# A change to a kernel

A Trainium2 kernel in Tile for eight cores. Each change is traced through the code before it is run; then its result is given, and at the end why.

## The inputs

From the reference program:

~~~python
kernel_name = 'mk_pixart_resid_d1_seqx_r4_7ef65d'
~~~

The reference program's inputs, by name, type and shape, before any split over the cores:

~~~text
x: bfloat16 [16, 128, 256]
ctx_1024: bfloat16 [16, 128, 256]
cond_1024: bfloat16 [16, 256]
L0_xcond_ln1_w: bfloat16 [256]
L0_xcond_ln1_b: bfloat16 [256]
L0_xcond_ln2_w: bfloat16 [256]
L0_xcond_ln2_b: bfloat16 [256]
L0_xcond_Wq: bfloat16 [1024, 256]
L0_xcond_Wkv: bfloat16 [2048, 256]
L0_xcond_Wo: bfloat16 [256, 1024]
L0_ffn_router_DE: bfloat16 [256, 8]
L0_ffn_w1_eDF: bfloat16 [8, 256, 704]
L0_ffn_w3_eDF: bfloat16 [8, 256, 704]
L0_ffn_w2_eFD: bfloat16 [8, 704, 256]
L0_ffn_ws1_DF: bfloat16 [256, 704]
L0_ffn_ws3_DF: bfloat16 [256, 704]
L0_ffn_ws2_FD: bfloat16 [704, 256]
~~~

## The kernel

This version passes the check below.

~~~python
import numpy as np
import ml_dtypes
import concourse.bass as bass
import concourse.tile as tile
from concourse import mybir
from concourse.libnrt import PhysicalAddress, get_dma_mask_from_physical, logical_to_physical_core_id
F32 = mybir.dt.float32
F16 = mybir.dt.float16
BF = mybir.dt.bfloat16
U32 = mybir.dt.uint32
I32 = mybir.dt.int32
ALU = mybir.AluOpType
ACT = mybir.ActivationFunctionType
AX = mybir.AxisListType
PSUM = bass.MemoryType.PSUM
ET = mybir.EngineType
B3 = ("core_a", "core_b", "hbm")
NF = 6
FT = 704 - 5 * 128
CAP = 64
def input_shard_spec():
    return {
        "x": (B3, None, None),
        "ctx_1024": (B3, None, None),
        "cond_1024": (B3, None),
    }
def kernel(tc: tile.TileContext, ins: dict, outs: list) -> None:
    nc = tc.nc
    x, ctx, cond = ins["x"], ins["ctx_1024"], ins["cond_1024"]
    out = outs[0]
    eye = np.eye(128, dtype=np.float32)
    ltri = np.triu(np.ones((128, 128), np.float32), 1)
    cb_np = np.concatenate([eye, ltri, np.ones((128, 128), np.float32), np.tile(np.arange(8) * CAP, (128, 1))], 1)
    cb_d = nc.inline_tensor(cb_np.astype(ml_dtypes.bfloat16), name="cb")
    cf_d = nc.inline_tensor(np.concatenate([eye, np.tile(np.arange(8, dtype=np.float32), (128, 1))], 1), name="cf")
    ci_d = nc.inline_tensor(np.tile(np.arange(8 * CAP), (128, 1)).astype(np.float16), name="ci")
    with (
        tc.tile_pool(name="w", bufs=1) as wp,
        tc.tile_pool(name="sb", bufs=2) as sb,
        tc.tile_pool(name="s3", bufs=4) as s3,
        tc.tile_pool(name="pb", bufs=4, space=PSUM) as pb,
    ):
        xin = wp.tile([128, 2, 256], BF, name="xin")
        cin = wp.tile([128, 2, 256], BF, name="cin")
        cb = wp.tile([128, 392], BF, name="cb_s")
        cf = wp.tile([128, 136], F32, name="cf_s")
        ci = wp.tile([128, 8 * CAP], F16, name="ci_s")
        pvr = wp.tile([6, 256], BF, name="pvr")
        wqT = wp.tile([128, 2, 1024], BF, name="wqT")
        wkvT = wp.tile([128, 2, 2048], BF, name="wkvT")
        wo = wp.tile([128, 2, 1024], BF, name="wo")
        rt = wp.tile([128, 2, 8], BF, name="rt")
        every = [wp.tile([128, 8, 256], BF, name=f"every{b}") for b in range(2)]
        res = [wp.tile([128, 256], BF, name=f"res{b}") for b in range(2)]
        nc.scalar.dma_start(out=xin[:], in_=x[:, :, :].rearrange("b p d -> p b d"))
        wq_d, wkv_d = ins["L0_xcond_Wq"], ins["L0_xcond_Wkv"]
        for d in range(2):
            nc.sync.dma_start_transpose(out=wqT[:, d, :], in_=wq_d[:, d * 128 : d * 128 + 128])
        nc.scalar.dma_start(out=cb[:], in_=cb_d[:, :])
        for i, n in enumerate(["ln2_w", "ln2_b", "ln1_w", "ln1_b"]):
            nc.gpsimd.dma_start(out=pvr[i : i + 1, :], in_=ins["L0_xcond_" + n][:].rearrange("(o d) -> o d", o=1))
        nc.scalar.dma_start(out=cin[:], in_=ctx[:, :, :].rearrange("b p d -> p b d"))
        nc.scalar.dma_start(out=pvr[4:6, :], in_=cond[:, :])
        for g in range(2):
            for d in range(2):
                nc.sync.dma_start_transpose(out=wkvT[:, d, g * 1024 : g * 1024 + 1024], in_=wkv_d[g * 1024 : g * 1024 + 1024, d * 128 : d * 128 + 128])
        nc.sync.dma_start(out=cf[:], in_=cf_d[:, :])
        nc.sync.dma_start(out=ci[:], in_=ci_d[:, :])
        nc.gpsimd.dma_start(out=rt[:], in_=ins["L0_ffn_router_DE"][:, :].rearrange("(t p) e -> p t e", p=128))
        nc.sync.dma_start(out=wo[:], in_=ins["L0_xcond_Wo"][:, :].rearrange("(t p) e -> p t e", p=128))
        identb, ltb, onesb, e64 = cb[:, 0:128], cb[:, 128:256], cb[:, 256:384], cb[:, 384:392]
        identf, iota8 = cf[:, 0:128], cf[:, 128:136]
        vv = nc.vector
        wu = wp.tile([128, 128], BF, name="wu")
        vv.memset(wu[:], 0.0)
        mhalf = wp.tile([128, 2], F32, name="mhalf")
        vv.memset(mhalf[:], -0.5)
        va = wp.tile([128, 4, 16, 65], BF, name="va")
        vv.memset(va[:, :, :, 64:65], 1.0)
        W1, W3, W2 = {}, {}, {}
        for e in [8, 0, 1, 2, 3, 4, 5, 6, 7]:
            w1 = wp.tile([128, 2, 768], BF, name=f"w1_{e}")
            w3 = wp.tile([128, 2, 768], BF, name=f"w3_{e}")
            w2 = wp.tile([128, NF, 256], BF, name=f"w2_{e}")
            if e < 8:
                s1, s3_, s2 = ins["L0_ffn_w1_eDF"][e], ins["L0_ffn_w3_eDF"][e], ins["L0_ffn_w2_eFD"][e]
            else:
                s1, s3_, s2 = ins["L0_ffn_ws1_DF"][:, :], ins["L0_ffn_ws3_DF"][:, :], ins["L0_ffn_ws2_FD"][:, :]
            vv.memset(w1[:, :, 704:768], 0.0)
            vv.memset(w3[:, :, 704:768], 0.0)
            vv.memset(w2[64:128, 5, :], 0.0)
            nc.sync.dma_start(out=w1[:, :, 0:704], in_=s1.rearrange("(t p) f -> p t f", p=128))
            nc.sync.dma_start(out=w3[:, :, 0:704], in_=s3_.rearrange("(t p) f -> p t f", p=128))
            nc.sync.dma_start(out=w2[:, 0:5, :], in_=s2[0:640, :].rearrange("(t p) d -> p t d", p=128))
            nc.sync.dma_start(out=w2[0:FT, 5, :], in_=s2[640:704, :])
            W1[e], W3[e], W2[e] = w1, w3, w2
        rtf = wp.tile([128, 2, 8], F32, name="rtf")
        lnf = wp.tile([128, 2, 6], F32, name="lnf")
        lsc = wp.tile([128, 2, 2], F32, name="lsc")
        lbi = wp.tile([128, 2, 2], F32, name="lbi")
        woT = wp.tile([128, 8, 256], BF, name="woT")
        kvT = [wp.tile([128, 2, 256], BF, name=f"kvT{b}") for b in range(2)]
        qT = [wp.tile([128, 8, 128], BF, name=f"qT{b}") for b in range(2)]
        kT = [wp.tile([128, 8, 256], BF, name=f"kT{b}") for b in range(2)]
        x2 = [wp.tile([128, 256], F32, name=f"x2_{b}") for b in range(2)]
        xn = [wp.tile([128, 256], BF, name=f"xn{b}") for b in range(2)]
        xnT = [wp.tile([128, 2, 128], BF, name=f"xnT{b}") for b in range(2)]
        mask = [wp.tile([128, 8], BF, name=f"mask{b}") for b in range(2)]
        Dg = [wp.tile([128, 8 * CAP], BF, name=f"Dg{b}") for b in range(2)]
        DT = [wp.tile([128, 4, 128], BF, name=f"DT{b}") for b in range(2)]
        on = [wp.tile([128, 16, 64], BF, name=f"on{b}") for b in range(2)]
        rcs = wp.tile([128, 32], F32, name="rcs")
        okc = wp.tile([128, 3], BF, name="okc")
        vcopy, acopy = vv.tensor_copy, nc.scalar.copy
        wue = wp.tile([128, 1], BF, name="wue")
        def transp(dst3, srcs, eng):
            p = pb.tile([128, 8, 128], BF, tag="pb", name="tp")
            for i, s in enumerate(srcs):
                nc.tensor.transpose(p[:, i, :], s, identb)
            eng(dst3, p[:, 0 : len(srcs), :])
        def rstd(mv, mul, add):
            t = s3.tile([128, 1], F32, name="rst")
            r = s3.tile([128, 1], F32, name="r")
            vv.tensor_scalar(t[:], mv[:, 1:2], mul, add, ALU.mult, ALU.add)
            nc.gpsimd.tensor_tensor(r[:], t[:], mhalf[:, 0:1], ALU.pow)
            return r
        def ln_stat(b, j):
            src = (cin, xin)[j]
            st = s3.tile([128, 6], F32, name="st")
            mv = s3.tile([128, 2], F32, name="mv")
            vv.bn_stats(st[:], src[:, b, :])
            vv.bn_aggr(mv[:], st[:])
            r = rstd(mv, *((1.0, 1e-5), (1.0 + 1e-5, 1e-10))[j])
            return b, j, src, mv, r
        def ln_norm(z):
            b, j, src, mv, r = z
            n = s3.tile([128, 256], BF, name="n")
            vv.tensor_scalar(n[:], src[:, b, :], mv[:, 0:1], r[:], ALU.subtract, ALU.mult)
            return b, j, n
        def ln_T(z, engs="va"):
            b, j, n = z
            p = pb.tile([128, 2, 128], BF, tag="pb", name="tpk")
            for d in range(2):
                nc.tensor.transpose(p[:, d, :], n[:, d * 128 : d * 128 + 128], identb)
            for d in range(2):
                sc = lnf[:, d, 2:3] if j == 0 else lsc[:, b, d : d + 1]
                bi = lnf[:, d, 3:4] if j == 0 else lbi[:, b, d : d + 1]
                dst = kvT[b][:, d, j * 128 : j * 128 + 128]
                if engs[d] == "v":
                    vv.tensor_scalar(dst, p[:, d, :], sc, bi, ALU.mult, ALU.add)
                else:
                    nc.scalar.activation(dst, p[:, d, :], ACT.Identity, bias=bi, scale=sc)
        def proj_q(b, u, eng):
            p = pb.tile([128, 4, 128], F32, tag="pb", name="pq")
            for i in range(4):
                t = u * 4 + i
                for d in range(2):
                    nc.tensor.matmul(p[:, i, :], wqT[:, d, t * 128 : t * 128 + 128], kvT[b][:, d, 128:256], start=d == 0, stop=d == 1)
            eng(qT[b][:, u * 4 : u * 4 + 4, :], p[:])
        def proj_k(b, u, eng):
            p = pb.tile([128, 2, 256], F32, tag="pb", name="pk")
            for i in range(2):
                t = u * 2 + i
                for d in range(2):
                    nc.tensor.matmul(p[:, i, :], wkvT[:, d, t * 128 : t * 128 + 128], kvT[b][:, d, :], start=d == 0, stop=d == 1)
            eng(kT[b][:, u * 2 : u * 2 + 2, :], p[:])
        def proj_v(b, j, g, eng):
            p = pb.tile([128, 512], F32, tag="pb", name="pv_")
            for d in range(2):
                nc.tensor.matmul(p[:], kvT[b][:, d, j * 128 : j * 128 + 128], wkvT[:, d, 1024 + g * 512 : 1536 + g * 512], start=d == 0, stop=d == 1)
            eng(va[:, b * 2 + j, g * 8 : g * 8 + 8, 0:64], p[:].rearrange("p (h f) -> p h f", f=64))
        pa_cm = tc.tile_pool(name="pa", bufs=2, space=PSUM)
        pa = pa_cm.__enter__()
        PTs = {}
        def S(b, g):
            ps = pa.tile([128, 2, 2, 2, 128], F32, tag="pa", name="ps")
            for i in range(2):
                t = g * 2 + i
                for kt in range(2):
                    for par in range(2):
                        rows = slice(par * 64, par * 64 + 64)
                        nc.tensor.matmul(ps[:, par, i, kt, :], kT[b][rows, t, kt * 128 : kt * 128 + 128], qT[b][rows, t, :], start=True, stop=True)
            PT = s3.tile([128, 2, 2, 2, 128], BF, tag="PT", name="PT")
            nc.scalar.activation(PT[:], ps[:], ACT.Exp, scale=0.125)
            PTs[b, g] = PT
        def AV(b, g):
            PT = PTs.pop((b, g))
            po = pb.tile([128, 4, 65], F32, tag="pb", name="po")
            for h in range(4):
                for kt in range(2):
                    nc.tensor.matmul(po[:, h, :], PT[:, h % 2, h // 2, kt, :], va[:, b * 2 + kt, g * 4 + h, :], start=kt == 0, stop=kt == 1)
            rc = rcs[:, b * 16 + g * 4 : b * 16 + g * 4 + 4].unsqueeze(2)
            vv.reciprocal(rc, po[:, :, 64:65])
            vv.tensor_tensor(on[b][:, g * 4 : g * 4 + 4, :], po[:, :, 0:64], rc.broadcast_to([128, 4, 64]), ALU.mult)
        ots = {}
        def on_T(b, half):
            if half == 0:
                ots[b] = sb.tile([128, 8, 128], BF, tag="ot", name="ot")
            onf = on[b][:].rearrange("p h f -> p (h f)")
            transp(ots[b][:, half * 4 : half * 4 + 4, :], [onf[:, t * 128 : t * 128 + 128] for t in range(half * 4, half * 4 + 4)], vcopy)
        xfs = {}
        def postA1(b):
            ot = ots[b]
            pw = pb.tile([128, 256], F32, tag="pb", name="pw")
            for t in range(8):
                nc.tensor.matmul(pw[:], ot[:, t, :], woT[:, t, :], start=t == 0, stop=t == 7)
            vv.tensor_tensor(x2[b][:], pw[:], xin[:, b, :], ALU.add)
            st = s3.tile([128, 6], F32, name="st")
            vv.bn_stats(st[:], x2[b][:])
            mv = s3.tile([128, 2], F32, name="mv")
            vv.bn_aggr(mv[:], st[:])
            xfs[b] = mv, rstd(mv, 1.0, 1e-5)
        def postA2(b):
            mv, r = xfs[b]
            xf = sb.tile([128, 256], F32, tag="xf", name="xf")
            vv.tensor_scalar(xf[:], x2[b][:], mv[:, 0:1], r[:, 0:1], ALU.subtract, ALU.mult)
            nc.gpsimd.tensor_copy(xn[b][:], xf[:])
            xfs[b] = xf
        xfTs = {}
        def postB(b):
            xf = xfs[b]
            xfT = sb.tile([128, 2, 128], F32, tag="xfT", name="xfT")
            p = pb.tile([128, 2, 128], F32, tag="pb", name="tpf")
            for d in range(2):
                nc.tensor.transpose(p[:, d, :], xf[:, d * 128 : d * 128 + 128], identf)
            vv.tensor_copy(xfT[:], p[:])
            nc.scalar.copy(xnT[b][:], p[:])
            xfTs[b] = xfT
        ixs, gts = {}, {}
        def postC(b):
            xfT = xfTs[b]
            pr = pb.tile([128, 8], F32, tag="pb", name="pr")
            for d in range(2):
                nc.tensor.matmul(pr[:], xfT[:, d, :], rtf[:, d, :], start=d == 0, stop=d == 1)
            m8 = sb.tile([128, 8], F32, name="m8")
            vv.max(m8[:], pr[:])
            ix = sb.tile([128, 8], U32, name="ix")
            vv.max_index(ix[:], m8[:], pr[:])
            ixf = sb.tile([128, 1], F32, name="ixf")
            vv.tensor_copy(ixf[:], ix[:, 0:1])
            vv.tensor_scalar(mask[b][:], iota8, ixf[:], None, ALU.is_equal)
            th = sb.tile([128, 1], F32, name="th")
            nc.scalar.activation(th[:], m8[:, 0:1], ACT.Tanh, scale=0.5)
            gt = sb.tile([128, 1], F32, name="gt")
            vv.tensor_scalar(gt[:], th[:], 0.5, 0.5, ALU.mult, ALU.add)
            ixs[b], gts[b] = ixf, gt
        def postD(b):
            pc = pb.tile([128, 8], F32, tag="pb", name="pc")
            nc.tensor.matmul(pc[:], onesb[0:1, :], e64[0:1, :], start=True, stop=False)
            if b == 1:
                nc.tensor.matmul(pc[:], onesb, mask[0][:], start=False, stop=False)
            nc.tensor.matmul(pc[:], ltb, mask[b][:], start=False, stop=True)
            junk = sb.tile([128, 8], F32, name="junk")
            slot = sb.tile([128, 1], F32, name="slot")
            vv.scalar_tensor_tensor(junk[:], pc[:], 1.0, mask[b][:], ALU.mult, ALU.mult, accum_out=slot[:])
            vv.tensor_scalar(Dg[b][:], ci[:], slot[:], gts[b][:], ALU.is_equal, ALU.mult)
            pos = sb.tile([128, 1], F32, name="pos")
            vv.scalar_tensor_tensor(pos[:], ixs[b][:], -float(CAP), slot[:], ALU.mult, ALU.add)
            vv.tensor_scalar(okc[:, 1 + b : 2 + b], pos[:], float(CAP), None, ALU.is_lt)
        def postE(b):
            p = pb.tile([128, 4, 128], BF, tag="pb", name="tpd")
            for q in range(4):
                nc.tensor.transpose(p[:, q, :], Dg[b][:, q * 128 : q * 128 + 128], identb)
            vv.tensor_scalar(DT[b][:], p[:], 0.0, None, ALU.is_gt)
        hss = [wp.tile([128, NF, 128], BF, name=f"hss{b}") for b in range(2)]
        def up(e, rhs, c0, k, n, dst):
            p1 = pc_.tile([128, 512], F32, tag="h", name="p1")
            p3 = pc_.tile([128, 512], F32, tag="h", name="p3")
            for p, W in ((p1, W1[e]), (p3, W3[e])):
                for c in range(c0, c0 + k):
                    for d in range(2):
                        nc.tensor.matmul(p[:, (c - c0) * n : (c - c0 + 1) * n], W[:, d, c * 128 : c * 128 + 128], rhs(d), start=d == 0, stop=d == 1)
            s = s3.tile([128, 512], BF, tag="s", name="s")
            nc.scalar.activation(s[:, 0 : k * n], p1[:, 0 : k * n], ACT.Silu)
            return lambda: vv.tensor_tensor(dst, s[:, 0 : k * n], p3[:, 0 : k * n], ALU.mult)
        def h_shared(b, c0, k):
            return up(8, lambda d: xnT[b][:, d, :], c0, k, 128, hss[b][:, c0 : c0 + k, :].rearrange("p c t -> p (c t)"))
        started = set()
        def w2_shared(b, c0=0, c1=NF):
            for c in range(c0, c1):
                nc.tensor.matmul(acc[b][:], hss[b][:, c, :], W2[8][:, c, :], start=b not in started, stop=False)
                started.add(b)
        hts = {}
        def h_exp(e):
            hts[e] = s3.tile([128, NF, CAP], BF, name="hTr")
            return up(e, lambda d: xgT[d][:, e * CAP : e * CAP + CAP], 0, NF, CAP, hts[e][:].rearrange("p c t -> p (c t)"))
        ops = {}
        def w2_exp(e):
            q, i = e // 2, e % 2
            if i == 0:
                ops[q] = pb.tile([128, 2, 128], F32, tag="pb", name="oT")
            for d in range(2):
                for c in range(NF):
                    nc.tensor.matmul(ops[q][:, d, i * CAP : i * CAP + CAP], W2[e][:, c, d * 128 : d * 128 + 128], hts[e][:, c, :], start=c == 0, stop=c == NF - 1)
        def oT_copy(q):
            oTs = sb.tile([128, 2, 128], BF, tag="oTs", name="oTs")
            vcopy(oTs[:], ops[q][:])
            ops[q] = oTs
        def scat(q):
            oTs = ops[q]
            p = pb.tile([128, 2, 128], BF, tag="pb", name="otp")
            for d in range(2):
                nc.tensor.transpose(p[:, d, :], oTs[:, d, :], identb)
            o = sb.tile([128, 256], BF, tag="o", name="o")
            vcopy(o[:], p[:].rearrange("p d t -> p (d t)"))
            ops[q] = o
        def scat2(q, bs=(0, 1)):
            for b in bs:
                nc.tensor.matmul(acc[b][:], DT[b][:, q, :], ops[q][:], start=b not in started, stop=q == 3)
                started.add(b)
        with tc.manual_schedule(engines={ET.PE, ET.Activation, ET.DVE, ET.Pool}):
            pwu = pb.tile([128, 128], F32, tag="pb", name="pwu")
            for i in range(42):
                nc.tensor.matmul(pwu[:], wu[:], wu[:], start=True, stop=True)
            nc.scalar.activation(wue[:], pwu[:, 0:1], ACT.Exp)
            zx0 = ln_stat(0, 1)
            zc0 = ln_stat(0, 0)
            nx0 = ln_norm(zx0)
            pvp = pb.tile([128, 2, 6], BF, tag="pb", name="pvp")
            for d in range(2):
                nc.tensor.transpose(pvp[:, d, :], pvr[:, d * 128 : d * 128 + 128], identb[0:6, 0:6])
            vcopy(lnf[:], pvp[:])
            vv.scalar_tensor_tensor(lsc[:, 0, :], lnf[:, :, 4], 1.0, lnf[:, :, 0], ALU.add, ALU.mult)
            vv.scalar_tensor_tensor(lbi[:, 0, :], lnf[:, :, 4], 1.0, lnf[:, :, 1], ALU.add, ALU.mult)
            vv.scalar_tensor_tensor(lsc[:, 1, :], lnf[:, :, 5], 1.0, lnf[:, :, 0], ALU.add, ALU.mult)
            vv.scalar_tensor_tensor(lbi[:, 1, :], lnf[:, :, 5], 1.0, lnf[:, :, 1], ALU.add, ALU.mult)
            vv.tensor_add(lbi[:, 0, :], lbi[:, 0, :], lnf[:, :, 4])
            vv.tensor_add(lbi[:, 1, :], lbi[:, 1, :], lnf[:, :, 5])
            ln_T(nx0)
            nc0 = ln_norm(zc0)
            ln_T(nc0)
            zx1 = ln_stat(1, 1)
            proj_q(0, 0, acopy)
            zc1 = ln_stat(1, 0)
            proj_k(0, 0, vcopy)
            proj_k(0, 1, vcopy)
            proj_q(0, 1, acopy)
            nx1 = ln_norm(zx1)
            S(0, 0)
            proj_k(0, 2, vcopy)
            ln_T(nx1, "vv")
            nc1 = ln_norm(zc1)
            S(0, 1)
            proj_k(0, 3, vcopy)
            ln_T(nc1, "vv")
            proj_v(0, 0, 0, acopy)
            S(0, 2)
            proj_v(0, 1, 0, vcopy)
            proj_v(0, 0, 1, acopy)
            S(0, 3)
            AV(0, 0)
            proj_v(0, 1, 1, vcopy)
            proj_q(1, 0, acopy)
            AV(0, 1)
            proj_k(1, 0, vcopy)
            AV(0, 2)
            transp(woT[:, :, 0:128], [wo[:, 0, t * 128 : t * 128 + 128] for t in range(8)], acopy)
            on_T(0, 0)
            AV(0, 3)
            proj_k(1, 1, vcopy)
            proj_q(1, 1, acopy)
            S(1, 0)
            transp(woT[:, :, 128:256], [wo[:, 1, t * 128 : t * 128 + 128] for t in range(8)], vcopy)
            vcopy(rtf[:], rt[:])
            on_T(0, 1)
            proj_k(1, 2, acopy)
            S(1, 1)
            proj_k(1, 3, vcopy)
            postA1(0)
            proj_v(1, 0, 0, acopy)
            S(1, 2)
            proj_v(1, 1, 0, vcopy)
            AV(1, 0)
            S(1, 3)
            proj_v(1, 0, 1, acopy)
            postA2(0)
            AV(1, 1)
            proj_v(1, 1, 1, vcopy)
            postB(0)
            AV(1, 2)
            on_T(1, 0)
            postC(0)
            AV(1, 3)
            postD(0)
            pa_cm.__exit__(None, None, None)
            pc_cm = tc.tile_pool(name="pc", bufs=4, space=PSUM)
            pc_ = pc_cm.__enter__()
            m1 = h_shared(0, 0, 4)
            postE(0)
            on_T(1, 1)
            m1()
            postA1(1)
            acc = [pb.tile([128, 256], F32, tag="pb", name=f"acc{b}") for b in range(2)]
            m = h_shared(0, 4, 2)
            xgT = [wp.tile([128, 8 * CAP], BF, name=f"xgT{d}") for d in range(2)]
            pg = [pc_.tile([128, 512], F32, tag="h", name=f"pg{d}") for d in range(2)]
            def gather(b):
                for d in range(2):
                    nc.tensor.matmul(pg[d][:], xn[b][:, d * 128 : d * 128 + 128], Dg[b][:], start=b == 0, stop=b == 1)
            m()
            postA2(1)
            w2_shared(0)
            postB(1)
            gather(0)
            postC(1)
            m1 = h_shared(1, 0, 4)
            postD(1)
            gather(1)
            for c0, c1 in ((0, 128), (128, 512)):
                vcopy(xgT[0][:, c0:c1], pg[0][:, c0:c1])
                acopy(xgT[1][:, c0:c1], pg[1][:, c0:c1])
            postE(1)
            m1()
            m = h_shared(1, 4, 2)
            m()
            gd = sb.tile([128, 32], F32, name="gd")
            gcnt = sb.tile([128, 1], F32, name="gcnt")
            vv.tensor_scalar(gd[:], rcs[:], 1e-25, None, ALU.is_ge)
            gj = sb.tile([128, 32], F32, name="gj")
            vv.scalar_tensor_tensor(gj[:], rcs[:], 1e25, gd[:], ALU.is_le, ALU.mult, accum_out=gcnt[:])
            vcopy(okc[:, 0:1], gcnt[:])
            pk_ = pb.tile([128, 3], F32, tag="pb", name="pk_")
            nc.tensor.matmul(pk_[:], onesb, okc[:], start=True, stop=True)
            tot = sb.tile([128, 1], F32, name="tot")
            vv.tensor_reduce(tot[:], pk_[:], axis=AX.X, op=ALU.add)
            bad = wp.tile([128, 1], I32, name="bad")
            vv.tensor_scalar(bad[:], tot[:], 4352.0, None, ALU.not_equal)
            for q in range(4):
                a, b = 2 * q, 2 * q + 1
                m = h_exp(a)
                if q > 1:
                    scat2(q - 2)
                if q:
                    w2_exp(a - 1)
                m()
                if q:
                    oT_copy(q - 1)
                m = h_exp(b)
                w2_exp(a)
                m()
                if q:
                    scat(q - 1)
            scat2(2)
            w2_shared(1, 0, 3)
            w2_exp(7)
            oT_copy(3)
            w2_shared(1, 3, 6)
            scat(3)
            scat2(3)
            for b in range(2):
                nc.gpsimd.memset(every[b][:], 0.0)
            for b in range(2):
                vv.tensor_tensor(res[b][:], acc[b][:], x2[b][:], ALU.add)
        bv = nc.values_load(bad[0:1, 0:1], min_val=0, max_val=1, skip_runtime_bounds_check_because="is_not_equal writes 0 or 1")
        with tc.If(bv, preferred_fallthrough_block=False):
            fallback(tc, sb, s3, pc_, pb, xin, qT, kT, va, woT, rtf, iota8, identb, identf, mhalf, W1, W3, W2, x2, xn, xnT, on, res)
        pc_cm.__exit__(None, None, None)
        with tc.collective(replica_groups=[list(range(8))], shared_outs=[every[0][:], every[1][:]], sems=2) as cc:
            for arm in tc.SwitchCoreId([ET.Pool], n=128):
                rank = arm.logical % 8
                root = logical_to_physical_core_id(arm.logical - rank, arm.node_id_4)
                pa_ = PhysicalAddress.from_phys(root, node_id=arm.node_id_4)
                if rank:
                    for b in range(2):
                        cc.remote_dma(
                            every[b][:, rank, :], res[b][:], remote_sem=cc.sems[b], pid=pa_.pnc, routing_id=pa_.rid,
                            dma_engine_mask=get_dma_mask_from_physical(int(arm), root),
                        )
                else:
                    n = 0
                    for r in range(1, 8):
                        src = logical_to_physical_core_id(arm.logical + r, arm.node_id_4)
                        n += bin(get_dma_mask_from_physical(src, root)).count("1")
                    cc.wait_entry_barrier(synchronizes=[every[0][:], every[1][:]])
                    for b in range(2):
                        cc.wait_inc(cc.sems[b], n, acquire=[every[b][:]])
        dst = out[:, :, :].rearrange("(r b) p d -> p r b d", b=2)
        for b in range(2):
            nc.scalar.dma_start(out=dst[:, 0, b, :], in_=res[b][:])
        nc.sync.dma_start(out=dst[:, 1:8, 0, :], in_=every[0][:, 1:8, :])
        nc.scalar.dma_start(out=dst[:, 1:8, 1, :], in_=every[1][:, 1:8, :])
def fallback(tc, sb, s3, pc_, pb, xin, qT, kT, va, woT, rtf, iota8, identb, identf, mhalf, W1, W3, W2, x2, xn, xnT, on, res):
    nc = tc.nc
    vv = nc.vector
    gm = [sb.tile([128, 8], F32, name=f"f_gm{b}") for b in range(2)]
    for b in range(2):
        for g in range(4):
            ps = [pc_.tile([128, 2, 256], F32, tag="h", name=f"f_ps{par}") for par in range(2)]
            for i in range(2):
                for par in range(2):
                    t = g * 2 + i
                    rows = slice(par * 64, par * 64 + 64)
                    nc.tensor.matmul(ps[par][:, i, :], qT[b][rows, t, :], kT[b][rows, t, :], start=True, stop=True)
            nm = sb.tile([128, 2, 2], F32, name="f_nm")
            for par in range(2):
                vv.tensor_reduce(nm[:, par, :], ps[par][:], axis=AX.X, op=ALU.max)
            nm2 = sb.tile([128, 2, 2], F32, name="f_nm2")
            vv.tensor_scalar(nm2[:], nm[:], -0.125, None, ALU.mult)
            P = s3.tile([128, 4, 256], BF, tag="PT", name="f_P")
            for i in range(2):
                for par in range(2):
                    nc.scalar.activation(P[:, i * 2 + par, :], ps[par][:, i, :], ACT.Exp, bias=nm2[:, par, i : i + 1], scale=0.125)
            pt = pb.tile([128, 8, 128], BF, tag="pb", name="f_pt")
            for h in range(4):
                for kt in range(2):
                    nc.tensor.transpose(pt[:, h * 2 + kt, :], P[:, h, kt * 128 : kt * 128 + 128], identb)
            PT = s3.tile([128, 8, 128], BF, tag="PT", name="f_PT")
            vv.tensor_copy(PT[:], pt[:])
            po = pb.tile([128, 4, 65], F32, tag="pb", name="f_po")
            for h in range(4):
                for kt in range(2):
                    nc.tensor.matmul(po[:, h, :], PT[:, h * 2 + kt, :], va[:, b * 2 + kt, g * 4 + h, :], start=kt == 0, stop=kt == 1)
            rc = sb.tile([128, 4, 1], F32, name="f_rc")
            vv.reciprocal(rc[:], po[:, :, 64:65])
            vv.tensor_tensor(on[b][:, g * 4 : g * 4 + 4, :], po[:, :, 0:64], rc[:].broadcast_to([128, 4, 64]), ALU.mult)
        onf = on[b][:].rearrange("p h f -> p (h f)")
        p = pb.tile([128, 8, 128], BF, tag="pb", name="f_tp")
        for t in range(8):
            nc.tensor.transpose(p[:, t, :], onf[:, t * 128 : t * 128 + 128], identb)
        ot = sb.tile([128, 8, 128], BF, tag="ot", name="f_ot")
        vv.tensor_copy(ot[:], p[:])
        pw = pb.tile([128, 256], F32, tag="pb", name="f_pw")
        for t in range(8):
            nc.tensor.matmul(pw[:], ot[:, t, :], woT[:, t, :], start=t == 0, stop=t == 7)
        vv.tensor_tensor(x2[b][:], pw[:], xin[:, b, :], ALU.add)
        st = sb.tile([128, 6], F32, name="f_st")
        vv.bn_stats(st[:], x2[b][:])
        mv = sb.tile([128, 2], F32, name="f_mv")
        vv.bn_aggr(mv[:], st[:])
        t_ = sb.tile([128, 1], F32, name="f_t")
        r = sb.tile([128, 1], F32, name="f_r")
        vv.tensor_scalar(t_[:], mv[:, 1:2], 1e-5, None, ALU.add)
        nc.gpsimd.tensor_tensor(r[:], t_[:], mhalf[:, 0:1], ALU.pow)
        xf = sb.tile([128, 256], F32, tag="xf", name="f_xf")
        vv.tensor_scalar(xf[:], x2[b][:], mv[:, 0:1], r[:], ALU.subtract, ALU.mult)
        vv.tensor_copy(xn[b][:], xf[:])
        p = pb.tile([128, 2, 128], F32, tag="pb", name="f_tpf")
        for d in range(2):
            nc.tensor.transpose(p[:, d, :], xf[:, d * 128 : d * 128 + 128], identf)
        xfT = sb.tile([128, 2, 128], F32, tag="xfT", name="f_xfT")
        vv.tensor_copy(xfT[:], p[:])
        vv.tensor_copy(xnT[b][:], p[:])
        pr = pb.tile([128, 8], F32, tag="pb", name="f_pr")
        for d in range(2):
            nc.tensor.matmul(pr[:], xfT[:, d, :], rtf[:, d, :], start=d == 0, stop=d == 1)
        m8 = sb.tile([128, 8], F32, name="f_m8")
        vv.max(m8[:], pr[:])
        ix = sb.tile([128, 8], U32, name="f_ix")
        vv.max_index(ix[:], m8[:], pr[:])
        ixf = sb.tile([128, 1], F32, name="f_ixf")
        vv.tensor_copy(ixf[:], ix[:, 0:1])
        th = sb.tile([128, 1], F32, name="f_th")
        nc.scalar.activation(th[:], m8[:, 0:1], ACT.Tanh, scale=0.5)
        gt = sb.tile([128, 1], F32, name="f_gt")
        vv.tensor_scalar(gt[:], th[:], 0.5, 0.5, ALU.mult, ALU.add)
        vv.tensor_scalar(gm[b][:], iota8, ixf[:], gt[:], ALU.is_equal, ALU.mult)
    for e in [8] + list(range(8)):
        for b in range(2):
            if e == 8:
                xg = xnT[b]
            else:
                g_ = sb.tile([128, 256], BF, tag="o", name="f_g")
                vv.tensor_scalar(g_[:], xn[b][:], gm[b][:, e : e + 1], None, ALU.mult)
                p = pb.tile([128, 2, 128], BF, tag="pb", name="f_tpg")
                for d in range(2):
                    nc.tensor.transpose(p[:, d, :], g_[:, d * 128 : d * 128 + 128], identb)
                xg = sb.tile([128, 2, 128], BF, tag="oTs", name="f_xg")
                vv.tensor_copy(xg[:], p[:])
            hT = sb.tile([128, NF, 128], BF, tag="hTs", name="f_hT")
            for c0, k in ((0, 4), (4, 2)):
                ph = [pc_.tile([128, 512], F32, tag="h", name=f"f_ph{j}") for j in range(2)]
                for j, W in ((0, W1[e]), (1, W3[e])):
                    for c in range(c0, c0 + k):
                        for d in range(2):
                            nc.tensor.matmul(ph[j][:, (c - c0) * 128 : (c - c0 + 1) * 128], W[:, d, c * 128 : c * 128 + 128], xg[:, d, :], start=d == 0, stop=d == 1)
                s = s3.tile([128, 512], BF, tag="s", name="f_s")
                nc.scalar.activation(s[:, 0 : k * 128], ph[0][:, 0 : k * 128], ACT.Silu)
                vv.tensor_tensor(hT[:, c0 : c0 + k, :].rearrange("p c t -> p (c t)"), s[:, 0 : k * 128], ph[1][:, 0 : k * 128], ALU.mult)
            pf = pb.tile([128, 256], F32, tag="pb", name="f_pf")
            for c in range(NF):
                nc.tensor.matmul(pf[:], hT[:, c, :], W2[e][:, c, :], start=c == 0, stop=c == NF - 1)
            vv.tensor_add(x2[b][:], x2[b][:], pf[:])
    for b in range(2):
        vv.tensor_copy(res[b][:], x2[b][:])
~~~

## The check

Each version is built for the chip and then run in the instruction-level simulator with its race detector on. The run must end, and the outputs must be finite and agree with the reference within bounds. A version can fail by a data race, a semaphore race, a deadlock, NaN or inf, wrong values, a read of memory that it has not written, or a refusal by the build. The simulator fills memory that was never written with NaN and refuses most reads of bytes that still belong to an earlier tile. Tile gives a tile its slot at its first write; tiles of one tag take their slots in the order in which the code first writes them, while other ready work may be reordered; a deadlock over slots is found when the kernel is built.

## Change 1, to the kernel above

~~~diff
--- before.py
+++ after.py
@@ -52,15 +52,15 @@
         rt = wp.tile([128, 2, 8], BF, name="rt")
         every = [wp.tile([128, 8, 256], BF, name=f"every{b}") for b in range(2)]
         res = [wp.tile([128, 256], BF, name=f"res{b}") for b in range(2)]
-        nc.scalar.dma_start(out=xin[:], in_=x[:, :, :].rearrange("b p d -> p b d"))
+        nc.sync.dma_start(out=xin[:], in_=x[:, :, :].rearrange("b p d -> p b d"))
+        nc.scalar.dma_start(out=cb[:], in_=cb_d[:, :])
+        nc.sync.dma_start(out=cin[:], in_=ctx[:, :, :].rearrange("b p d -> p b d"))
+        nc.scalar.dma_start(out=pvr[4:6, :], in_=cond[:, :])
+        for i, n in enumerate(["ln2_w", "ln2_b", "ln1_w", "ln1_b"]):
+            nc.gpsimd.dma_start(out=pvr[i : i + 1, :], in_=ins["L0_xcond_" + n][:].rearrange("(o d) -> o d", o=1))
         wq_d, wkv_d = ins["L0_xcond_Wq"], ins["L0_xcond_Wkv"]
         for d in range(2):
             nc.sync.dma_start_transpose(out=wqT[:, d, :], in_=wq_d[:, d * 128 : d * 128 + 128])
-        nc.scalar.dma_start(out=cb[:], in_=cb_d[:, :])
-        for i, n in enumerate(["ln2_w", "ln2_b", "ln1_w", "ln1_b"]):
-            nc.gpsimd.dma_start(out=pvr[i : i + 1, :], in_=ins["L0_xcond_" + n][:].rearrange("(o d) -> o d", o=1))
-        nc.scalar.dma_start(out=cin[:], in_=ctx[:, :, :].rearrange("b p d -> p b d"))
-        nc.scalar.dma_start(out=pvr[4:6, :], in_=cond[:, :])
         for g in range(2):
             for d in range(2):
                 nc.sync.dma_start_transpose(out=wkvT[:, d, g * 1024 : g * 1024 + 1024], in_=wkv_d[g * 1024 : g * 1024 + 1024, d * 128 : d * 128 + 128])
@@ -110,7 +110,7 @@
         DT = [wp.tile([128, 4, 128], BF, name=f"DT{b}") for b in range(2)]
         on = [wp.tile([128, 16, 64], BF, name=f"on{b}") for b in range(2)]
         rcs = wp.tile([128, 32], F32, name="rcs")
-        okc = wp.tile([128, 3], BF, name="okc")
+        rtc = wp.tile([128, 2, 8], F32, name="rtc")
         vcopy, acopy = vv.tensor_copy, nc.scalar.copy
         wue = wp.tile([128, 1], BF, name="wue")
         def transp(dst3, srcs, eng):
@@ -118,24 +118,23 @@
             for i, s in enumerate(srcs):
                 nc.tensor.transpose(p[:, i, :], s, identb)
             eng(dst3, p[:, 0 : len(srcs), :])
-        def rstd(mv, mul, add):
-            t = s3.tile([128, 1], F32, name="rst")
-            r = s3.tile([128, 1], F32, name="r")
-            vv.tensor_scalar(t[:], mv[:, 1:2], mul, add, ALU.mult, ALU.add)
-            nc.gpsimd.tensor_tensor(r[:], t[:], mhalf[:, 0:1], ALU.pow)
-            return r
-        def ln_stat(b, j):
-            src = (cin, xin)[j]
-            st = s3.tile([128, 6], F32, name="st")
-            mv = s3.tile([128, 2], F32, name="mv")
-            vv.bn_stats(st[:], src[:, b, :])
-            vv.bn_aggr(mv[:], st[:])
-            r = rstd(mv, *((1.0, 1e-5), (1.0 + 1e-5, 1e-10))[j])
-            return b, j, src, mv, r
-        def ln_norm(z):
-            b, j, src, mv, r = z
+        def ln_stat(b):
+            mv = s3.tile([128, 2, 2], F32, name="mv")
+            t = s3.tile([128, 2], F32, name="rst")
+            r = s3.tile([128, 2], F32, name="r")
+            sts = [s3.tile([128, 6], F32, name=f"st{j}") for j in range(2)]
+            for j, src in ((1, xin), (0, cin)):
+                vv.bn_stats(sts[j][:], src[:, b, :])
+            for j in (1, 0):
+                vv.bn_aggr(mv[:, j, :], sts[j][:])
+            for j, (mul, add) in ((1, (1.0 + 1e-5, 1e-10)), (0, (1.0, 1e-5))):
+                vv.tensor_scalar(t[:, j : j + 1], mv[:, j, 1:2], mul, add, ALU.mult, ALU.add)
+            nc.gpsimd.tensor_tensor(r[:], t[:], mhalf[:], ALU.pow)
+            return mv, r
+        def ln_norm(b, j, z):
+            mv, r = z
             n = s3.tile([128, 256], BF, name="n")
-            vv.tensor_scalar(n[:], src[:, b, :], mv[:, 0:1], r[:], ALU.subtract, ALU.mult)
+            vv.tensor_scalar(n[:], (cin, xin)[j][:, b, :], mv[:, j, 0:1], r[:, j : j + 1], ALU.subtract, ALU.mult)
             return b, j, n
         def ln_T(z, engs="va"):
             b, j, n = z
@@ -198,52 +197,53 @@
                 ots[b] = sb.tile([128, 8, 128], BF, tag="ot", name="ot")
             onf = on[b][:].rearrange("p h f -> p (h f)")
             transp(ots[b][:, half * 4 : half * 4 + 4, :], [onf[:, t * 128 : t * 128 + 128] for t in range(half * 4, half * 4 + 4)], vcopy)
-        xfs = {}
-        def postA1(b):
+        mvs, rs, rhs_ = {}, {}, {}
+        def postA(b):
             ot = ots[b]
             pw = pb.tile([128, 256], F32, tag="pb", name="pw")
             for t in range(8):
                 nc.tensor.matmul(pw[:], ot[:, t, :], woT[:, t, :], start=t == 0, stop=t == 7)
             vv.tensor_tensor(x2[b][:], pw[:], xin[:, b, :], ALU.add)
-            st = s3.tile([128, 6], F32, name="st")
+        def postStat(b):
+            st = s3.tile([128, 6], F32, name="st0")
             vv.bn_stats(st[:], x2[b][:])
-            mv = s3.tile([128, 2], F32, name="mv")
+            mv = s3.tile([128, 2], F32, name="mv2")
             vv.bn_aggr(mv[:], st[:])
-            xfs[b] = mv, rstd(mv, 1.0, 1e-5)
-        def postA2(b):
-            mv, r = xfs[b]
-            xf = sb.tile([128, 256], F32, tag="xf", name="xf")
-            vv.tensor_scalar(xf[:], x2[b][:], mv[:, 0:1], r[:, 0:1], ALU.subtract, ALU.mult)
-            nc.gpsimd.tensor_copy(xn[b][:], xf[:])
-            xfs[b] = xf
+            r = s3.tile([128, 2], F32, name="r")
+            nc.gpsimd.scalar_tensor_tensor(r[:, 0:1], mv[:, 1:2], 1e-5, mhalf[:, 0:1], ALU.add, ALU.pow)
+            nc.gpsimd.tensor_scalar(r[:, 1:2], r[:, 0:1], 0.5, None, ALU.mult)
+            mvs[b], rs[b] = mv, r
+        def postN(b):
+            vv.tensor_scalar(xn[b][:], x2[b][:], mvs[b][:, 0:1], rs[b][:, 0:1], ALU.subtract, ALU.mult)
+        def postNT(b):
+            p = pb.tile([128, 2, 128], BF, tag="pb", name="tpn")
+            for d in range(2):
+                nc.tensor.transpose(p[:, d, :], xn[b][:, d * 128 : d * 128 + 128], identb)
+            nc.scalar.copy(xnT[b][:], p[:])
         xfTs = {}
         def postB(b):
-            xf = xfs[b]
             xfT = sb.tile([128, 2, 128], F32, tag="xfT", name="xfT")
             p = pb.tile([128, 2, 128], F32, tag="pb", name="tpf")
             for d in range(2):
-                nc.tensor.transpose(p[:, d, :], xf[:, d * 128 : d * 128 + 128], identf)
+                nc.tensor.transpose(p[:, d, :], x2[b][:, d * 128 : d * 128 + 128], identf)
             vv.tensor_copy(xfT[:], p[:])
-            nc.scalar.copy(xnT[b][:], p[:])
             xfTs[b] = xfT
-        ixs, gts = {}, {}
+        prs, m8s, gts = {}, {}, {}
         def postC(b):
             xfT = xfTs[b]
             pr = pb.tile([128, 8], F32, tag="pb", name="pr")
             for d in range(2):
-                nc.tensor.matmul(pr[:], xfT[:, d, :], rtf[:, d, :], start=d == 0, stop=d == 1)
+                nc.tensor.matmul(pr[:], xfT[:, d, :], rtc[:, d, :], start=d == 0, stop=d == 1)
             m8 = sb.tile([128, 8], F32, name="m8")
             vv.max(m8[:], pr[:])
-            ix = sb.tile([128, 8], U32, name="ix")
-            vv.max_index(ix[:], m8[:], pr[:])
-            ixf = sb.tile([128, 1], F32, name="ixf")
-            vv.tensor_copy(ixf[:], ix[:, 0:1])
-            vv.tensor_scalar(mask[b][:], iota8, ixf[:], None, ALU.is_equal)
+            vv.tensor_scalar(mask[b][:], pr[:], m8[:, 0:1], None, ALU.is_equal)
+            m8s[b] = m8
+        def postG(b):
             th = sb.tile([128, 1], F32, name="th")
-            nc.scalar.activation(th[:], m8[:, 0:1], ACT.Tanh, scale=0.5)
+            nc.scalar.activation(th[:], m8s[b][:, 0:1], ACT.Tanh, scale=rs[b][:, 1:2])
             gt = sb.tile([128, 1], F32, name="gt")
             vv.tensor_scalar(gt[:], th[:], 0.5, 0.5, ALU.mult, ALU.add)
-            ixs[b], gts[b] = ixf, gt
+            gts[b] = gt
         def postD(b):
             pc = pb.tile([128, 8], F32, tag="pb", name="pc")
             nc.tensor.matmul(pc[:], onesb[0:1, :], e64[0:1, :], start=True, stop=False)
@@ -254,9 +254,6 @@
             slot = sb.tile([128, 1], F32, name="slot")
             vv.scalar_tensor_tensor(junk[:], pc[:], 1.0, mask[b][:], ALU.mult, ALU.mult, accum_out=slot[:])
             vv.tensor_scalar(Dg[b][:], ci[:], slot[:], gts[b][:], ALU.is_equal, ALU.mult)
-            pos = sb.tile([128, 1], F32, name="pos")
-            vv.scalar_tensor_tensor(pos[:], ixs[b][:], -float(CAP), slot[:], ALU.mult, ALU.add)
-            vv.tensor_scalar(okc[:, 1 + b : 2 + b], pos[:], float(CAP), None, ALU.is_lt)
         def postE(b):
             p = pb.tile([128, 4, 128], BF, tag="pb", name="tpd")
             for q in range(4):
@@ -313,37 +310,34 @@
             for i in range(42):
                 nc.tensor.matmul(pwu[:], wu[:], wu[:], start=True, stop=True)
             nc.scalar.activation(wue[:], pwu[:, 0:1], ACT.Exp)
-            zx0 = ln_stat(0, 1)
-            zc0 = ln_stat(0, 0)
-            nx0 = ln_norm(zx0)
+            z0 = ln_stat(0)
             pvp = pb.tile([128, 2, 6], BF, tag="pb", name="pvp")
             for d in range(2):
                 nc.tensor.transpose(pvp[:, d, :], pvr[:, d * 128 : d * 128 + 128], identb[0:6, 0:6])
-            vcopy(lnf[:], pvp[:])
-            vv.scalar_tensor_tensor(lsc[:, 0, :], lnf[:, :, 4], 1.0, lnf[:, :, 0], ALU.add, ALU.mult)
-            vv.scalar_tensor_tensor(lbi[:, 0, :], lnf[:, :, 4], 1.0, lnf[:, :, 1], ALU.add, ALU.mult)
-            vv.scalar_tensor_tensor(lsc[:, 1, :], lnf[:, :, 5], 1.0, lnf[:, :, 0], ALU.add, ALU.mult)
-            vv.scalar_tensor_tensor(lbi[:, 1, :], lnf[:, :, 5], 1.0, lnf[:, :, 1], ALU.add, ALU.mult)
-            vv.tensor_add(lbi[:, 0, :], lbi[:, 0, :], lnf[:, :, 4])
-            vv.tensor_add(lbi[:, 1, :], lbi[:, 1, :], lnf[:, :, 5])
+            acopy(lnf[:], pvp[:])
+            nx0 = ln_norm(0, 1, z0)
+            nc0 = ln_norm(0, 0, z0)
+            for b in range(2):
+                vv.scalar_tensor_tensor(lsc[:, b, :], lnf[:, :, 4 + b], 1.0, lnf[:, :, 0], ALU.add, ALU.mult)
+                vv.scalar_tensor_tensor(lbi[:, b, :], lnf[:, :, 4 + b], 1.0, lnf[:, :, 1], ALU.add, ALU.mult)
+            for b in range(2):
+                vv.tensor_add(lbi[:, b, :], lbi[:, b, :], lnf[:, :, 4 + b])
             ln_T(nx0)
-            nc0 = ln_norm(zc0)
             ln_T(nc0)
-            zx1 = ln_stat(1, 1)
             proj_q(0, 0, acopy)
-            zc1 = ln_stat(1, 0)
             proj_k(0, 0, vcopy)
+            z1 = ln_stat(1)
             proj_k(0, 1, vcopy)
             proj_q(0, 1, acopy)
-            nx1 = ln_norm(zx1)
             S(0, 0)
+            nx1 = ln_norm(1, 1, z1)
             proj_k(0, 2, vcopy)
-            ln_T(nx1, "vv")
-            nc1 = ln_norm(zc1)
+            nc1 = ln_norm(1, 0, z1)
             S(0, 1)
             proj_k(0, 3, vcopy)
+            ln_T(nx1, "vv")
+            proj_v(0, 0, 0, acopy)
             ln_T(nc1, "vv")
-            proj_v(0, 0, 0, acopy)
             S(0, 2)
             proj_v(0, 1, 0, vcopy)
             proj_v(0, 0, 1, acopy)
@@ -357,74 +351,98 @@
             transp(woT[:, :, 0:128], [wo[:, 0, t * 128 : t * 128 + 128] for t in range(8)], acopy)
             on_T(0, 0)
             AV(0, 3)
+            transp(woT[:, :, 128:256], [wo[:, 1, t * 128 : t * 128 + 128] for t in range(8)], vcopy)
+            proj_q(1, 1, acopy)
             proj_k(1, 1, vcopy)
-            proj_q(1, 1, acopy)
+            on_T(0, 1)
             S(1, 0)
-            transp(woT[:, :, 128:256], [wo[:, 1, t * 128 : t * 128 + 128] for t in range(8)], vcopy)
+            prt = pb.tile([128, 8], F32, tag="pb", name="prt")
+            for d in range(2):
+                nc.tensor.matmul(prt[:], onesb, rt[:, d, :], start=d == 0, stop=d == 1)
+            proj_k(1, 2, acopy)
+            postA(0)
+            S(1, 1)
             vcopy(rtf[:], rt[:])
-            on_T(0, 1)
-            proj_k(1, 2, acopy)
-            S(1, 1)
+            for d in range(2):
+                vv.scalar_tensor_tensor(rtc[:, d, :], prt[:], -1.0 / 256, rtf[:, d, :], ALU.mult, ALU.add)
+            postStat(0)
             proj_k(1, 3, vcopy)
-            postA1(0)
             proj_v(1, 0, 0, acopy)
+            postN(0)
             S(1, 2)
             proj_v(1, 1, 0, vcopy)
+            proj_v(1, 0, 1, acopy)
+            S(1, 3)
+            postB(0)
             AV(1, 0)
-            S(1, 3)
-            proj_v(1, 0, 1, acopy)
-            postA2(0)
+            proj_v(1, 1, 1, vcopy)
+            postC(0)
+            postNT(0)
             AV(1, 1)
-            proj_v(1, 1, 1, vcopy)
-            postB(0)
+            postG(0)
+            on_T(1, 0)
             AV(1, 2)
-            on_T(1, 0)
-            postC(0)
+            postD(0)
             AV(1, 3)
-            postD(0)
             pa_cm.__exit__(None, None, None)
             pc_cm = tc.tile_pool(name="pc", bufs=4, space=PSUM)
             pc_ = pc_cm.__enter__()
             m1 = h_shared(0, 0, 4)
+            on_T(1, 1)
             postE(0)
-            on_T(1, 1)
             m1()
-            postA1(1)
+            postA(1)
             acc = [pb.tile([128, 256], F32, tag="pb", name=f"acc{b}") for b in range(2)]
             m = h_shared(0, 4, 2)
             xgT = [wp.tile([128, 8 * CAP], BF, name=f"xgT{d}") for d in range(2)]
-            pg = [pc_.tile([128, 512], F32, tag="h", name=f"pg{d}") for d in range(2)]
             def gather(b):
                 for d in range(2):
                     nc.tensor.matmul(pg[d][:], xn[b][:, d * 128 : d * 128 + 128], Dg[b][:], start=b == 0, stop=b == 1)
+            postB(1)
             m()
-            postA2(1)
-            w2_shared(0)
-            postB(1)
+            postStat(1)
+            pg = [pc_.tile([128, 512], F32, tag="h", name=f"pg{d}") for d in range(2)]
             gather(0)
             postC(1)
-            m1 = h_shared(1, 0, 4)
+            w2_shared(0, 0, 3)
+            postN(1)
+            postG(1)
             postD(1)
+            postNT(1)
+            w2_shared(0, 3, 6)
             gather(1)
             for c0, c1 in ((0, 128), (128, 512)):
                 vcopy(xgT[0][:, c0:c1], pg[0][:, c0:c1])
                 acopy(xgT[1][:, c0:c1], pg[1][:, c0:c1])
+            m1 = h_shared(1, 0, 4)
             postE(1)
             m1()
+            gd = sb.tile([128, 32], F32, name="gd")
+            gcnt = sb.tile([128, 1], F32, name="gcnt")
+            gj = sb.tile([128, 32], F32, name="gj")
+            gcb = sb.tile([128, 1], BF, name="gcb")
+            c9 = sb.tile([128, 9], F32, name="c9")
+            tot = sb.tile([128, 1], F32, name="tot")
+            n8 = sb.tile([128, 1], F32, name="n8")
+            bad = wp.tile([128, 1], I32, name="bad")
+            def guard1():
+                vv.tensor_scalar(gd[:], rcs[:], 1e-25, None, ALU.is_ge)
+                vv.scalar_tensor_tensor(gj[:], rcs[:], 1e25, gd[:], ALU.is_le, ALU.mult, accum_out=gcnt[:])
+                vcopy(gcb[:], gcnt[:])
+            def guard2():
+                pk_ = pb.tile([128, 9], F32, tag="pb", name="pk_")
+                for b in range(2):
+                    nc.tensor.matmul(pk_[:, 0:8], onesb, mask[b][:], start=b == 0, stop=b == 1)
+                nc.tensor.matmul(pk_[:, 8:9], onesb, gcb[:], start=True, stop=True)
+                vcopy(c9[:], pk_[:])
+            def guard3():
+                vv.tensor_reduce(tot[:], c9[:], axis=AX.X, op=ALU.add)
+                vv.tensor_scalar(c9[:, 0:8], c9[:, 0:8], float(CAP), None, ALU.is_le)
+                vv.tensor_reduce(n8[:], c9[:, 0:8], axis=AX.X, op=ALU.add)
+                vv.scalar_tensor_tensor(tot[:], n8[:], 65536.0, tot[:], ALU.mult, ALU.add)
+                vv.tensor_scalar(bad[:], tot[:], 8 * 65536.0 + 4352.0, None, ALU.not_equal)
             m = h_shared(1, 4, 2)
             m()
-            gd = sb.tile([128, 32], F32, name="gd")
-            gcnt = sb.tile([128, 1], F32, name="gcnt")
-            vv.tensor_scalar(gd[:], rcs[:], 1e-25, None, ALU.is_ge)
-            gj = sb.tile([128, 32], F32, name="gj")
-            vv.scalar_tensor_tensor(gj[:], rcs[:], 1e25, gd[:], ALU.is_le, ALU.mult, accum_out=gcnt[:])
-            vcopy(okc[:, 0:1], gcnt[:])
-            pk_ = pb.tile([128, 3], F32, tag="pb", name="pk_")
-            nc.tensor.matmul(pk_[:], onesb, okc[:], start=True, stop=True)
-            tot = sb.tile([128, 1], F32, name="tot")
-            vv.tensor_reduce(tot[:], pk_[:], axis=AX.X, op=ALU.add)
-            bad = wp.tile([128, 1], I32, name="bad")
-            vv.tensor_scalar(bad[:], tot[:], 4352.0, None, ALU.not_equal)
             for q in range(4):
                 a, b = 2 * q, 2 * q + 1
                 m = h_exp(a)
@@ -440,8 +458,14 @@
                 m()
                 if q:
                     scat(q - 1)
+                else:
+                    guard1()
+                if q == 1:
+                    guard2()
+                if q == 2:
+                    guard3()
+            w2_shared(1, 0, 3)
             scat2(2)
-            w2_shared(1, 0, 3)
             w2_exp(7)
             oT_copy(3)
             w2_shared(1, 3, 6)
~~~

### Trace

1. Hunks in order.
 - Loads: `xin` and `cin` move to `nc.sync`, `cb` and `pvr[4:6]` stay on `nc.scalar`, and the `wqT` transposes come later.
 - `okc` goes and `rtc` [128,2,8] F32 comes.
 - `ln_stat` covers both j, with `mv` [128,2,2], `rst`/`r` [128,2], tags `st0`/`st1`. `ln_norm` takes (b, j, z).
 - `postA1`/`postA2` split into `postA`, `postStat`, `postN`, `postNT`. `postB` transposes `x2`. `postC` makes the mask by equality, and `postG` is new. `postD` loses `pos`.
 - The schedule is reordered and `prt` (tag `pb`) is added. `pg` and `h_shared(1,0,4)` move.
 - The guard becomes `guard1..3`, with `c9`, `gcb`, `n8` and `pk_` of 9 columns.
 - The tail swaps `w2_shared(1,0,3)` with `scat2(2)`.

2. Loads. Could the new order put two transposing streams in flight? Every `dma_start_transpose` remains on `nc.sync`, one stream. Plain copies beside it need nothing by the Trainium skill's DMA page. `pvr` rows 0..3 and 4..5 are disjoint, and both are read only by the `pvp` transposes, after tracked writes.

3. `ln_stat(0)`. `sts[1]` comes from `xin` and `sts[0]` from `cin`. `bn_aggr` fills `mv[:,1,:]` and then `mv[:,0,:]`. `t` columns 1 and 0 both get values before `nc.gpsimd.tensor_tensor(r[:], t[:], mhalf[:], ALU.pow)`. `mhalf` is [128,2] and memset whole, so no byte is unwritten. The constants match the old ones: j=1 gets (1+1e-5, 1e-10), j=0 gets (1.0, 1e-5). Operands are SBUF, as Pool requires.
 Slots: `r` has four first writes in all (z0, z1, two `postStat`) and `bufs=4`. `st0` and `n` also have four each, so nothing is recycled.

4. `acopy(lnf[:], pvp[:])` reads BF PSUM and writes F32 SBUF, allowed on ScalarE. `lsc` and `lbi` are computed for b 0 and 1 before `ln_T(nx0)`. The final add of `lnf[:,:,4+b]` is kept.

5. Attention order. Does each S and AV have its inputs?
 - `S(0,0)` needs `proj_k(0,0)` and `proj_q(0,0)`; both precede it. `S(0,2)` needs `proj_k(0,2)` and `proj_q(0,1)`; present. `ln_T(nx1)` and `ln_T(nc1)` both precede `proj_q(1,0)` and `proj_k(1,0)`.
 - `S(1,1)` needs `proj_k(1,1)`, which stands before `S(1,0)`. `S(1,2)` needs k(1,2) and q(1,1); `S(1,3)` needs k(1,3). All are earlier.
 - `AV(1,2)` reads heads 8..11 from `proj_v(1,0,1)` and `proj_v(1,1,1)`, both earlier.

6. `PT` slots. `S(1,3)` now precedes `AV(1,0)`, so four PTs of b=1 live together. With `bufs=4`, would PE wait on its own later AV? `S(1,0)` comes after `AV(0,3)`, so all four b=0 tiles are already popped and read. Four fit exactly, with no cycle. `ps` rotates over two slots, each released by its Exp, which sits in ACT order ahead of the next use.

7. `prt` group. Two matmuls, `onesb` by `rt[:,d,:]`, start at d=0 and stop at d=1, giving column sums over 256 rows in every partition. `rtc` = prt·(-1/256) + `rtf`. One PSUM input and one SBUF input is legal. `vcopy(rtf[:], rt[:])` stands before it. While `prt` waits for DVE, `pk` (1,2) and `pw` take two more of four `pb` slots. ACT and the earlier DVE add release those, so no cycle forms. `postC(0)` comes later than `rtc`.

8. Router algebra. x2 @ (rt − colmean) equals (x2 − mean) @ rt. The omitted factor r is positive, so the argmax is kept. `postG` multiplies by `rs[b][:,1:2]` = 0.5·r inside Tanh, matching the old scale 0.5 of the normalized logit. The products remain fp32 with `identf`, so rounding changes only at fp32 level.

9. Mask. `is_equal` compares `pr` with `m8[:,0:1]`, the maximum of the same fp32 values, so a unique maximum gives one 1. A tie gives two, which makes the guard sum exceed 4352 and takes the fallback. The fallback uses `iota8` and `rtf`, both still written.

10. Pool statistics. `nc.gpsimd.scalar_tensor_tensor(r[:, 0:1], mv[:, 1:2], 1e-5, mhalf[:, 0:1], ALU.add, ALU.pow)` computes (var+1e-5)^-0.5. All operands are SBUF F32. Is this form legal on Pool? The Trainium skill does not say; `pow` itself ran there through `tensor_tensor`. This stays a residual risk. The following `tensor_scalar` reads column 0 under a Tile-made wait, and `r` is complete before `postG`.

11. Consumers of the split. `postNT(0)` writes `xnT[0]` before `h_shared(0,0,4)`. `postNT(1)` precedes `h_shared(1,0,4)`. `postN(1)` and `postD(1)` precede `gather(1)`. `postG` precedes `postD` for both b, so `gts[b]` exists.

12. `pc` slots. `h_shared(0,0,4)` takes 2 and `m1()` ends them. `h_shared(0,4,2)` takes 2 and `m()` ends them before `pg` is first written. `pg` holds 2 until the copies, which come before `h_shared(1,0,4)`. The closure `gather` looks up `pg` when called, after its assignment. At most 4 are live.

13. `pb` slots. `acc[0]` is first written at `w2_shared(0,0,3)`. From there `pc`, `tpn` and `tpd` are each drained at once. At q=1, `acc[0]`, oT1, otp and `pk_` make four. At q=2, `acc[1]` starts in `scat2(0)`, after `pk_` is read by `vcopy(c9[:], pk_[:])`, already queued earlier on DVE. Then `acc[0]`, `acc[1]`, oT2 and otp make four, and each transient one drains.

14. Guard matmuls share one bank. The mask group stops at b=1, then `pk_[:, 8:9]` starts. The PSUM page says the start clears bits in the bank, not data, and the closed group gets no further add. All nine columns are written.
 Values: counts sum to 256, `gcnt` is 32 per row, and 32·128=4096, giving 4352. `tot` is reduced before `c9[:,0:8]` is overwritten by `is_le` 64. `n8`=8 gives 524288+4352, exact in fp32. 32 is exact in BF. `rcs` is complete after `AV(1,3)`. `bad` is written at q=2, before `values_load`.

15. Tail. `acc[1]` was started by `scat2(0)`, so `w2_shared(1,0,3)` accumulates with start False in either order. `scat2(3)` carries the stop. `ops[2]` is ready from `scat(2)`.

16. Weighing. No slot cycle, unwritten byte or algebra fault was found. The riskiest access is `pg` sharing tag `h`, closed by `m()` preceding `gather(0)`. The remaining doubt is the Pool `scalar_tensor_tensor` with `pow`, where the builder could refuse. The forecast is a pass.

Verdict before the run: it passes the check (chance of passing: 85 in 100).

### Result

The version was refused by the build.

~~~text
ValueError: I-637: Engine Pool is invalid for TensorScalarPtr instruction. Must be DVE. A scalar_tensor_tensor runs only on the Vector engine (DVE), and the compiler refuses the program. Use nc.vector.scalar_tensor_tensor
~~~

## Trying a fix

Step 10 doubted this call: I-637 refuses `nc.gpsimd.scalar_tensor_tensor` in `postStat`, the only one on Pool, because TensorScalarPtr in that form must be DVE. The repair needs var + 1e-5 and the power separately; `ln_stat` already adds on DVE and runs `pow` through Pool `tensor_tensor`, so it follows that pair.

~~~diff
--- before.py
+++ after.py
@@ -211,5 +211,7 @@
             vv.bn_aggr(mv[:], st[:])
             r = s3.tile([128, 2], F32, name="r")
-            nc.gpsimd.scalar_tensor_tensor(r[:, 0:1], mv[:, 1:2], 1e-5, mhalf[:, 0:1], ALU.add, ALU.pow)
+            t = s3.tile([128, 2], F32, name="rst")
+            vv.tensor_scalar(t[:, 0:1], mv[:, 1:2], 1e-5, None, ALU.add)
+            nc.gpsimd.tensor_tensor(r[:, 0:1], t[:, 0:1], mhalf[:, 0:1], ALU.pow)
             nc.gpsimd.tensor_scalar(r[:, 1:2], r[:, 0:1], 0.5, None, ALU.mult)
             mvs[b], rs[b] = mv, r
~~~

Both replacement forms already build elsewhere in the kernel, and Tile orders DVE's write of `t` before Pool's read. Tag `rst` reaches four first writes with four buffers, so nothing is recycled. The Pool `tensor_scalar` by 0.5 was never reached by a completed build and could be refused next. The other hidden risk is wrong values from the rewritten router. Neither looks likely, so a pass is expected. Chance of passing: 86 in 100.

The patched version passed the check.

The run confirms that the build accepts `postStat` with the addition on `vv` and the power on Pool, and that the values agree with the reference; the patched version was not run on a chip. The patch cures the fault for the check. It gives up the fused instruction and puts one more operation on DVE. An addition through `nc.gpsimd.tensor_scalar` might keep it on Pool; no run tested that.

## Why change 1 failed

The rule that decides the case is an engine rule for an instruction form, and it comes from the message: a `scalar_tensor_tensor` runs only on the Vector engine. Shapes, dtypes and memories play no part. Before the change, `rstd` protected these lines: `vv.tensor_scalar` added the epsilon and Pool took only the power, through `tensor_tensor`. Every `scalar_tensor_tensor` was then written with `vv`.

On a chip. The build refuses this version, so no program exists and nothing reaches a chip.

The trace in hindsight. Step 10 stood on the fault. It quoted the line, asked whether the form is legal on Pool, and left it as "a residual risk"; step 16 then forecast a pass. SBUF F32 operands and an accepted `pow` through `tensor_tensor` were allowed to stand in for the legality of a different instruction. The printed code gave a hint: the removed `rstd` split the work over two engines, and every other `scalar_tensor_tensor` is on `vv`. That is a hint and not proof; the rule itself has to be known.

Step 13 holds: its four tiles at q=1 are an upper bound that fits `bufs=4`, and `pk_` is read by a copy queued on DVE before `acc[1]` starts. Step 16 named the `pg` slots as the riskiest access, while the new Pool instruction deserved that place. No second fault showed: the patched version passed with the Pool `tensor_scalar` by 0.5 unchanged.

To carry over. When a change fuses two instructions or moves one to another engine, check that the engine accepts that very instruction form; legal operands and an accepted ALU operation in another form do not show it. A `scalar_tensor_tensor` must be on the Vector engine.
